# A change to a kernel

A Trainium2 kernel in raw Bass. Each change is traced through the code before it is run; then its result is given, and at the end why.

## The inputs

The reference program's inputs, by name, type and shape:

~~~text
L0_attn_x: float32 [2, 1024, 128]
L0_attn_Wq: float32 [128, 128]
L0_attn_bq: float32 [128]
L0_attn_Wk: float32 [128, 128]
L0_attn_bk: float32 [128]
L0_attn_Wv: float32 [128, 128]
L0_attn_bv: float32 [128]
L0_attn_Wp: float32 [128, 128]
L0_attn_bp: float32 [128]
L0_attn_rel_bias_table: float32 [32, 16]
L0_ffn_Wr: float32 [128, 8]
L0_ffn_norm_w: float32 [8, 128]
L0_ffn_Wg: float32 [8, 128, 256]
L0_ffn_Wu: float32 [8, 128, 256]
L0_ffn_Wd: float32 [8, 256, 128]
L0_ffn_f_norm: float32 [128]
L0_ffn_fWg: float32 [128, 64]
L0_ffn_fWu: float32 [128, 64]
L0_ffn_fWd: float32 [64, 128]
~~~

## The kernel

This version passes the check below. Parts that the changes do not touch are left out, as marked.

~~~python
from contextlib import ExitStack
import concourse.bass as bass
from concourse import mybir
F32 = mybir.dt.float32
BF16 = mybir.dt.bfloat16
U32 = mybir.dt.uint32
I32 = mybir.dt.int32
ALU = mybir.AluOpType
ACT = mybir.ActivationFunctionType
AX = mybir.AxisListType
P = 128
B, T, C = 2, 1024, 128
H, D = 16, 8
TPB = T // P
TT = B * TPB
HG = 4
NG = B * H // HG
CH = 4
NCH = TT // CH
CW = CH * P
NB = 32
NV = 3 * P
QK_ROWS = 9 * D
M_ROW = QK_ROWS
VW = 32
E_NUM, FF, F4, CAP = 8, 256, 64, 512
STACK_IN = 6 * 16
WARM_FIRST, WARM_STACK = 8, 8
NBUF = 3
PBUF = 4
ROW = C + 4
SCALE = float(D) ** -0.5
LN_EPS, RMS_EPS = 1e-5, 1e-6
FAR = 1.0e6
BIG = 3.0e38
UNITS = [(0, 0), (0, 1), (0, 2), (0, 3), (1, 0), (1, 4), (1, 1), (1, 5), (1, 2), (1, 6), (1, 3), (1, 7)]
NU = len(UNITS)
SUNITS = [(0, (0, 1, 2, 3))] + [(t, hs) for t in (1, 2, 3) for hs in ((0, 1), (2, 3))] \
    + [(t, (g,)) for t in (4, 5, 6, 7) for g in range(HG)]
AV_LAG = 3
AV_AT = [0, 3, 1, 0, 4, 4, 3, 2, 3, 4, 3, 2]
Y_AT = (10, 4)
S_AT = [0, 0, 2, 3, 5, 7, 12, 13, 18, 21, 24, 25, 28, 30, 32, 34, 38, 40, 41, 44, 46, 48, 50]
M_AT = 58
def first_col(qb, kt):
    return max(0, kt - CH * qb) * P
def near(qb, kt):
    lo, hi = max(kt, CH * qb), min(kt + 2, CH * qb + CH)
    return (lo - CH * qb) * P, (hi - CH * qb) * P, (lo - kt) * P
NEAR = [n for n, u in enumerate(UNITS) if near(*u)[0] < near(*u)[1]]
NN = len(NEAR)
def s_offset(t, k):
    return k * (t + 1) * P if t < 2 else k * 512
SPANS = [(0, TPB), (TPB, TT)]
SPAN_ENDS = {end // CH - 1: i for i, (_, end) in enumerate(SPANS)}
SPAN_STARTS = {first: i for i, (first, _) in enumerate(SPANS)}
TOKENS_AT = {0: [("A", 0), ("A", 1)], 1: [("B", 0), ("B", 1)], 5: [("C", 0), ("C", 1)], 6: [("D", 0)],
             9: [("A", 2), ("X", 0), ("E", 0)], 10: [("NEAR", 10)], 11: [("NEAR", 11), ("B", 2)]}
LAST_NEAR = [10, 11]
TOKENS_LAST = [("A", 3), ("B", 3), ("F", 0), ("F", 1), ("C", 2), ("C", 3), ("D", 1), ("X", 1), ("E", 1),
               ("F", 2), ("F", 3), ("G", 0), ("G", 1), ("G", 2), ("G", 3)]
def exp_plan(last):
    out = []
    for u in range(NU):
        back = -1 if u < AV_LAG else 0
        tile = (u - AV_LAG) % NU
        items = [("ST", u, g) for g in range(HG)]
        av = [("AV", tile, back)]
        if tile == NU - 1 or tile == CH - 1:
            av.append(("EVAC", 1 if tile == NU - 1 else 0, back))
        items[AV_AT[u]:AV_AT[u]] = av
        if u == Y_AT[1]:
            items.append(("Y", 1, -1))
        if u == Y_AT[0] - 2 * last:
            items.append(("Y", 0, 0))
        out += items
    return out
def plan(prev, do_s, do_t, last):
    out = []
    for n, item in enumerate(exp_plan(last) + [None]):
        if do_s:
            out += [("S", su) for su in range(len(SUNITS)) if S_AT[su] == n]
            if n == M_AT:
                out.append(("M",))
        if item and do_t and (prev or item[0] == "ST" or item[-1] == 0):
            out.append(item)
        if last and item and item[0] == "ST" and item[2] == HG - 1:
            out += TOKENS_AT.get(item[1], [])
    if last:
        out += [("AV", t, 0) for t in range(NU - AV_LAG, NU)] + [("EVAC", 1, 0), ("Y", 1, 0)]
    return out
def positive(v):
    return not isinstance(v, int) or v > 0
def layer_kernel(nc, x, Wq, bq, Wk, bk, Wv, bv, Wp, bp, table, Wr, norm_w, Wg, Wu, Wd, f_norm,
                 fWg, fWu, fWd, c_wide, c_onehot, c_mask, c_rows, c_ones, out):
    ctx = ExitStack()
    with ctx:
        def sb(name, shape, dt=F32):
            return ctx.enter_context(nc.sbuf_tensor(name, shape, dt))
        def sem(name):
            return ctx.enter_context(nc.semaphore(name))
        q_parts = nc.dram_tensor("q_parts", [NG, 3, D, HG * T], BF16, kind="Internal")
        k_parts = nc.dram_tensor("k_parts", [NG, 3, D, HG * T], BF16, kind="Internal")
        g_vec = nc.dram_tensor("g_vec", [H, P, NV], F32, kind="Internal")
        r_vec = nc.dram_tensor("r_vec", [H, P, NV], BF16, kind="Internal")
        slots = nc.dram_tensor("slots", [E_NUM * CAP, ROW], F32, kind="Internal")
        ps_slot = ctx.enter_context(nc.psum_tensor("ps_slot", [P, 2, 1024], F32))
        ps_st = ctx.enter_context(nc.psum_tensor("ps_st", [P, 3, 512], F32))
        ps_av = ctx.enter_context(nc.psum_tensor("ps_av", [P, 512], F32))
        wide = sb("wide", [P, 2 * T + 4 * P + E_NUM + TT])
        cos_t, sin_t = wide[:, 0:T], wide[:, T:2 * T]
        ident = wide[:, 2 * T:2 * T + P]
        below = wide[:, 2 * T + P:2 * T + 2 * P]
        swap = wide[:, 2 * T + 2 * P:2 * T + 4 * P]
        expert_no = wide[:, 2 * T + 4 * P:2 * T + 4 * P + E_NUM]
        token_no = wide[:, 2 * T + 4 * P + E_NUM:2 * T + 4 * P + E_NUM + TT]
        onehot = sb("onehot", [NB, 2 * NV])
        vmask = sb("vmask", [H, 2, NV])
        tab = sb("tab", [NB, H])
        ident_b = sb("ident_b", [P, P], BF16)
        below_b = sb("below_b", [P, P], BF16)
        ones_b = sb("ones_b", [P, P], BF16)
        x_sb = sb("x_sb", [P, TT, C])
        w_attn = sb("w_attn", [P, 8, C])
        bcol = sb("bcol", [P, 2])
        bcol_perm = sb("bcol_perm", [P, 4])
        bv_row = sb("bv_row", [P, C])
        bp_row = sb("bp_row", [P, C])
        stats = sb("stats", [P, TT, 6])
        mv = sb("mv", [P, TT, 2])
# ... lines 131 to 136 left out
        f_all = sb("f_all", [P, H * 2 * P])
        b_all = sb("b_all", [P, H * 2 * P], BF16)
# ... lines 139 to 157 left out
        g_sb = y_raw[0:H, 0, 0:NV]
        r_sb = y_raw[0:H, 1, 0:NV // 2].bitcast(BF16)
# ... lines 160 to 166 left out
        def stack_floats(st, buf, n):
            return st[:, buf, :, :].rearrange("p g t -> p (g t)").bitcast(F32).rearrange("p (e f) -> p e f", e=n)
        wg_all, wu_all = stack_floats(q_stack, 2, E_NUM), stack_floats(k_stack, 2, E_NUM)
        wd_all = stack_floats(k_stack, 0, 2 * E_NUM)
        def col(i, n=1):
            return small[:, i * TT:(i + n) * TT].rearrange("p (t k) -> p t k", k=n)
# ... lines 173 to 200 left out
        const_b = sem("const_b")
# ... lines 202 to 217 left out
        v_ps = sem("v_ps")
        v_done = sem("v_done")
        bswap_ps = sem("bswap_ps")
        bswap_sb = sem("bswap_sb")
        vec_ps = sem("vec_ps")
        vec_exp = sem("vec_exp")
        vec_done = sem("vec_done")
        vec_out = sem("vec_out")
        toep_in = sem("toep_in")
        xb_done = sem("xb_done")
        stack_in = [sem(f"stack_in{i}") for i in range(NBUF)]
        factors_in = [sem(f"factors_in{i}") for i in range(NBUF)]
        slot_full = sem("slot_full")
        slot_used = sem("slot_used")
        scores = sem("scores")
        exp_done = sem("exp_done")
        near_done = sem("near_done")
        last_near_done = sem("last_near_done")
        av_done = sem("av_done")
# ... lines 237 to 241 left out
        mrows_in = sem("mrows_in")
# ... lines 243 to 282 left out
        block = ctx.enter_context(nc.Block())
        def step_args(i):
            return [(2 + 3 * i + j, (2 + j) % NBUF, i + (2 + j) // NBUF) for j in range(3)]
        def slot_base(s):
            if isinstance(s, int) and s < 2:
                return 24 * s
            return 26 * s - 3
        def base_parity(s):
            return slot_base(s) % 2 if isinstance(s, int) else 1
        def load_tiles(eng, dst, vec):
            src = bass.AP(tensor=vec, offset=P - 1, ap=[[NV - 1, P], [P * NV, H], [1, 2 * P]])
            eng.dma_start(dst[:, :].rearrange("p (h c) -> p h c", h=H), src).then_inc(toep_in, 16)
        def load_group(eng, dst, src, n, buf, sems):
            w = HG * 2 * P
            eng.dma_start(dst[:, buf, :, :].rearrange("p g c -> p (g c)"),
                          src[:, bass.ds((n % (H // HG)) * w, w)]).then_inc(sems[buf], 16)
        @block.sync
        def _(sp):
            for c in range(NCH):
                sp.dma_start(x_sb[:, c * CH:(c + 1) * CH, :], x_tiles[:, c * CH:(c + 1) * CH, :]).then_inc(x_in[c], 16)
# ... lines 303 to 305 left out
            def store_parts(c):
                for i, dst in enumerate((q_parts, k_parts)):
                    sp.wait_ge(part_lo, 2 * c + i + 1)
                    for a in range(3):
                        n0, tok = (c // 2) * 4, (c % 2) * CW
                        ap = bass.AP(tensor=dst, offset=(n0 * 3 + a) * HG * D * T + tok,
                                     ap=[[3 * HG * D * T, 4], [T, HG * D], [1, CW]])
                        sp.dma_start(ap, part_f[i][c % 2][:, a, :]).then_inc(parts_out[i][c % 2], 16)
            sp.dma_start(bp_row[:, :], bass.AP(tensor=bp.tensor, offset=0, ap=[[0, P], [1, C]])).then_inc(late_in, 16)
            sp.dma_start(e_norm[:, :], norm_w.rearrange("e h -> h e"), allow_slow_non_contiguous=True).then_inc(late_in, 16)
            sp.dma_start(router[:, :], Wr[:, :]).then_inc(late_in, 16)
            sp.dma_start(fn_col[:, :], f_norm.rearrange("(p a) -> p a", a=1)).then_inc(late_in, 16)
            sp.dma_start(fw[:, 0:F4], fWg[:, :]).then_inc(fw_in, 16)
            sp.dma_start(fw[:, F4:2 * F4], fWu[:, :]).then_inc(fw_in, 16)
            sp.dma_start(fw[0:F4, 2 * F4:2 * F4 + C], fWd[:, :]).then_inc(fw_in, 16)
            def store_vector(dst, vec):
                src = bass.AP(tensor=vec.tensor, offset=vec.offset, ap=[list(vec.ap[0]), [0, P], [1, NV]])
                sp.dma_start(dst[:, :, :], src).then_inc(vec_out, 16)
            sp.wait_ge(vec_done, 2)
            store_vector(r_vec, r_sb)
            sp.wait_ge(zeroed, 2)
            sp.dma_start(k_stack[M_ROW:M_ROW + 3, :, :, :].rearrange("p a b c -> p (a b c)").bitcast(F32),
                         c_ones[0:3, :]).then_inc(ones_in, 16)
            sp.wait_ge(vec_out, 16)
            load_tiles(sp, b_all, r_vec)
            store_parts(0)
            store_parts(1)
            def load_stack(n, buf):
                for a in range(3):
                    sp.dma_start(q_stack[24 * a:24 * a + 24, buf, :, :].rearrange("p g t -> p (g t)"),
                                 bass.AP(tensor=q_parts, offset=n * (3 * HG * D * T) + a * (HG * D * T),
                                         ap=[[0, 3], [HG * T, D], [1, HG * T]])).then_inc(stack_in[buf], 16)
                sp.dma_start(k_stack[0:QK_ROWS, buf, :, :].rearrange("p g t -> p (g t)"),
                             bass.AP(tensor=k_parts, offset=n * (3 * HG * D * T),
                                     ap=[[0, 3], [HG * T, 3 * D], [1, HG * T]])).then_inc(stack_in[buf], 16)
                sp.dma_start(q_stack[M_ROW:M_ROW + 3, buf, :, :].rearrange("p g t -> p (g t)").bitcast(F32),
                             c_ones[3:6, 0:HG * T // 2]).then_inc(stack_in[buf], 16)
                load_group(sp, b_grp, b_all, n, buf, stack_in)
            for i in range(2):
                for j in range(2):
                    sp.wait_ge(parts_out[i][j], 1 * 48)
            sp.wait_ge(toep_in, 16)
            load_stack(0, 0)
            store_vector(g_vec, g_sb)
            load_stack(1, 1)
            store_parts(2)
            store_parts(3)
            for e in range(E_NUM):
                sp.dma_start(slots[e * CAP:(e + 1) * CAP, :], c_rows[:, :]).then_inc(init_out, 16)
            sp.dma_start(out[B * T:B * T + CAP, :], c_rows[:, 0:C]).then_inc(trash_out, 16)
            for i in range(2):
                for j in range(2):
                    sp.wait_ge(parts_out[i][j], 2 * 48)
            def step(s, buf, fill, more=True):
                if more:
                    if positive(48 * (s - 1)):
                        sp.wait_ge(near_done, NN * (s - 1))
                        sp.sem_inc(stack_free, 1)
                    load_stack((s + 1) % NG, (buf + 1) % NBUF)
                    load_group(sp, f_grp, f_all, s + 1, (buf + 1) % NBUF, factors_in)
                sp.wait_ge(mrows_sb, s + 1)
                sp.dma_start(q_stack[M_ROW:M_ROW + 3, buf, :, :].rearrange("a g (t p) -> a (g t) p", p=P),
                             max_rows[:, :]).then_inc(mrows_in, 16)
            step(0, 0, 0, more=False)
            sp.wait_ge(toep_in, 32)
            step(1, 1, 0)
            for s in range(2, NG):
                step(s, s % NBUF, s // NBUF, more=(s + 1 < NG))
            sp.wait_ge(near_done, NN * (NG - 1))
            for dst, src in ((wg_all, Wg), (wu_all, Wu)):
                sp.dma_start(dst, src.rearrange("e h f -> h e f")).then_inc(ew_in, 16)
            sp.dma_start(wd_all, Wd.rearrange("e (c p) h -> p (e c) h", p=P)).then_inc(ew_in, 16)
            def load_slots(e, i):
                src = slots[bass.ds(e * CAP, CAP), :].rearrange("(p j) c -> p j c", j=4)
                sp.dma_start(slot_in[i], src).then_inc(es_in[i], 16)
            sp.wait_ge(dispatched, 2 * TT * 16)
            load_slots(0, 0)
# ... lines 383 to 385 left out
            def more_slots(e, i):
                sp.wait_ge(ewt_done, 2 * (e - 1))
                sp.sem_inc(slots_free, 1)
                load_slots(e, i)
# ... lines 390 to 393 left out
        def _(pool):
            pool.memset(ones_b[:, :], 1.0).then_inc(const_b, 1)
            flat = [st[:, :, :, :].rearrange("p a b c -> p (a b c)").bitcast(F32) for st in (q_stack, k_stack)]
            pool.memset(flat[0], 0.0).then_inc(zeroed, 1)
            pool.wait_ge(w_in, 64)
            for i in range(2):
                src = w_attn[:, i, :].rearrange("p (n g d) -> p n d g", g=HG, d=D)
                plain = w_attn[:, 4 + i, :].rearrange("p (n d g) -> p n d g", g=HG, d=D)
                other = w_attn[:, 6 + i, :].rearrange("p (n d g) -> p n d g", g=HG, d=D)
                pool.tensor_copy(plain, src).then_inc(swapped, 1)
                for a in range(2):
                    d0, d1 = a * D // 2, (1 - a) * D // 2
                    pool.tensor_copy(other[:, :, d0:d0 + D // 2, :], src[:, :, d1:d1 + D // 2, :]).then_inc(swapped, 1)
            pool.memset(flat[1], 0.0).then_inc(zeroed, 1)
            pool.memset(v_grp[:, :, :, :, :], 0.0).then_inc(zeroed, 1)
# ... lines 409 to 424 left out
            def step(s, buf, fill, last=False):
                fbuf = (buf - 1) % NBUF
                pool.wait_ge(factors_in[fbuf], 16 * (fill + 1))
                for r, u in enumerate(NEAR):
                    if last and u in LAST_NEAR:
                        continue
                    qb, kt = UNITS[u]
                    lo, hi, fo = near(qb, kt)
                    pr = probs[:, u % PBUF, :, lo:hi]
                    pool.wait_ge(exp_done, 48 * (s - 1) + HG * (u + 1))
                    if fo == 0:
                        diag = probs[:, u % PBUF, :, lo:lo + P]
                        pool.sem_inc(tile_seen, 1)
                        pool.affine_select(out=diag, in_=diag, compare_op=ALU.is_ge, fill=0.0, base=0,
                                           pattern=[[0, HG], [1, P]], channel_multiplier=-1).then_inc(masked, 1)
                        pool.wait_ge(masked, TPB * (s - 1) + kt + 1)
                    pool.tensor_tensor(pr, pr, f_grp[:, fbuf, :, fo:fo + hi - lo], ALU.mult).then_inc(near_done, 1)
# ... lines 442 to 456 left out
            def add_rows(e, i):
                pool.wait_ge(eo_done, 5 * (e + 1))
                if positive(e):
                    pool.wait_ge(added, 64 * e)
                    pool.sem_inc(add_turn, 1)
                for j in range(4):
                    pool.indirect_dma_start(out[:, :], bass.IndirectOffsetOnAxis(ap=e_tok[:, i, j:j + 1], axis=0),
                                            e_out[i][:, j, :], None, bounds_check=B * T + CAP - 1,
                                            oob_is_err=True, compute_op=ALU.add).then_inc(added, 16)
# ... lines 466 to 472 left out
        def _(act):
            act.dma_start(wide[:, 2 * T:], c_wide[:, 2 * T:]).then_inc(c_in, 16)
            act.dma_start(bcol[:, 0:1], bq.rearrange("(p a) -> p a", a=1)).then_inc(c_in, 16)
            act.dma_start(bcol[:, 1:2], bk.rearrange("(p a) -> p a", a=1)).then_inc(c_in, 16)
            act.dma_start(onehot[:, :], c_onehot[:, :]).then_inc(t_in, 16)
            act.dma_start(tab[:, :], table[:, :]).then_inc(t_in, 16)
            act.dma_start(vmask[:, :, :], c_mask[:, :, :]).then_inc(t_in, 16)
            act.dma_start(wide[:, 0:2 * T], c_wide[:, 0:2 * T]).then_inc(rope_in, 16)
            act.dma_start(bv_row[:, :], bass.AP(tensor=bv.tensor, offset=0, ap=[[0, P], [1, C]])).then_inc(rope_in, 16)
            def copy_xnT(c):
                act.wait_ge(xnT_ps, c + 1)
                if c >= 2:
                    act.wait_ge(v_ps, c - 1)
                act.activation(xnT[c % 2], ps_av[:, :], ACT.Copy).then_inc(xnT_sb, 1)
            act.wait_ge(vec_ps, 2)
            act.activation(g_sb, ps_st[0:H, 1, 0:NV], ACT.Exp, scale=SCALE).then_inc(vec_exp, 1)
            copy_xnT(0)
            for c in range(NCH):
                for i in range(2):
                    act.wait_ge(rope_done, 2 * c + i + 1)
                    if c >= 2:
                        act.wait_ge(parts_out[i][c % 2], 48 * (c // 2))
                    act.activation(part_f[i][c % 2][:, 0, :], qk_f[i], ACT.Copy).then_inc(part_hi, 1)
                    if i == 0 and c + 1 < NCH:
                        copy_xnT(c + 1)
                for i in range(2):
                    act.wait_ge(rest_done, 2 * c + i + 1)
                    act.activation(part_f[i][c % 2][:, 1, :], qk_rest[i], ACT.Copy).then_inc(part_mid, 1)
            def copy_v(n, buf):
                act.activation(v_grp[:, buf, :, :, 0:D],
                               v_all[:, bass.ds(n, 1), :].rearrange("p a (t g d) -> p (a t) g d", g=HG, d=D),
                               ACT.Copy).then_inc(v_copied, 1)
            def token_exp(b):
                act.wait_ge(ex_ready, b + 1)
                part = col(16, 9)[:, SPANS[b][0]:SPANS[b][1], :]
                act.activation(part, part, ACT.Exp).then_inc(ex_done, 1)
            def step(s, buf, fill, prev=True, do_s=True, last=False):
                for what in plan(prev, do_s, True, last):
                    if what[0] == "X":
                        token_exp(what[1])
                    if what[0] == "M":
                        copy_v(s, buf)
                    if what[0] == "ST":
                        u, g = what[1:]
                        qb, kt = UNITS[u]
                        c0 = first_col(qb, kt)
                        if g == 0 and (u >= PBUF or positive(NU * (s - 1))):
                            act.wait_ge(av_done, NU * (s - 1) + u - PBUF + 1)
                        n = HG * u + g
                        act.wait_ge(scores, 48 * (s - 1) + n + 1)
                        act.activation(probs[:, u % PBUF, g, c0:512], ps_st[:, n % 3, c0:512], ACT.Exp,
                                       scale=SCALE).then_inc(exp_done, 1)
                    if what[0] == "EVAC":
                        qb, back = what[1:]
                        act.wait_ge(av_done, NU * (s + back) - (NU - 4 if qb == 0 else 0))
                        old = 2 * (s + back - 1) + (1 if qb else -1)
                        if positive(old):
                            act.wait_ge(y_rcp_done, old)
                        act.activation(y_raw[:, qb, :], ps_av[:, :], ACT.Copy).then_inc(y_evac, 1)
            act.wait_ge(vec_out, 32)
            load_tiles(act, f_all, g_vec)
            act.wait_ge(toep_in, 32)
            load_group(act, f_grp, f_all, 0, 0, factors_in)
            load_group(act, f_grp, f_all, 1, 1, factors_in)
            act.wait_ge(part_lo, 2 * NCH)
            for i in range(2):
                for j in range(2):
                    act.wait_ge(parts_out[i][j], 48 * NCH // 2)
            act.wait_ge(vec_out, 32)
            act.wait_ge(v_done, NCH)
            act.wait_ge(fixed, 1)
# ... lines 544 to 549 left out
            for kind, c in TOKENS_LAST:
                if kind == "X":
                    token_exp(c)
                elif kind == "F":
                    act.wait_ge(fgu_ps, c + 1)
                    if c >= 2:
                        act.wait_ge(f_act_done, c - 1)
                    act.activation(tmp_g[0:F4, c % 2, :], ps_st[0:F4, 2 * (c % 2), :], ACT.Gelu).then_inc(f_gelu, 1)
            def turned(e, i):
                act.wait_ge(eT_ps, e + 1)
                if positive(e - 1):
                    act.wait_ge(gu_ps, 2 * (e - 1))
                act.activation(slotT[i], ps_slot[:, 0, i * 512:(i + 1) * 512], ACT.Copy).then_inc(eT_sb, 1)
            def gelu(e, i):
                for c in range(2):
                    act.wait_ge(gu_ps, 2 * e + c + 1)
                    if positive(2 * e + c - 1):
                        act.wait_ge(e_gated, 2 * e + c - 1)
                    act.activation(tmp_g[:, c, :], ps_st[:, c, :], ACT.Gelu).then_inc(e_gelu, 1)
            act.wait_ge(f_act_done, NCH)
            for e in range(2):
                turned(e, e)
                gelu(e, e)
            with act.Fori(1, E_NUM // 2) as k:
                for i in range(2):
                    turned(2 * k + i, i)
                    gelu(2 * k + i, i)
        @block.tensor
        def _(pe):
            def keep_warm(n):
                some = wide[:, 2 * T:2 * T + 2 * P].bitcast(BF16)
                with pe.Fori(0, n):
                    pe.matmul(ps_av[:, :], ones_b[:, :], some, start=True, stop=True)
            pe.wait_ge(c_in, 48)
            pe.wait_ge(const_b, 3)
            keep_warm(WARM_FIRST)
            pe.wait_ge(t_in, 48)
            for v in range(2):
                pe.matmul(ps_st[0:H, 1 + v, 0:NV], tab[:, :], onehot[:, v * NV:(v + 1) * NV],
                          start=True, stop=True).then_inc(vec_ps, 1)
            pe.wait_ge(c_in, 48)
            for i in range(2):
                mm = pe.matmul(ps_st[:, 0, 2 * i:2 * i + 2], swap[:, i * P:(i + 1) * P], bcol[:, :], start=True, stop=True)
            mm.then_inc(bswap_ps, 1)
            pe.wait_ge(swapped, 6)
            pe.wait_ge(bswap_sb, 1)
            def turn_xn(c):
                pe.wait_ge(xn_done, CH * (c + 1))
                if c >= 1:
                    pe.wait_ge(xnT_sb, c)
                for t in range(CH):
                    mm = pe.transpose(ps_av[:, t * P:(t + 1) * P], xn[c % 2][:, t, :], ident)
                mm.then_inc(xnT_ps, 1)
            turn_xn(0)
            for c in range(NCH):
# ... lines 605 to 615 left out
                for t in range(CH):
                    mm = pe.matmul(ps_st[:, 0, t * P:(t + 1) * P], xnT[c % 2][:, t * P:(t + 1) * P], w_attn[:, 2, :],
                                   start=True, stop=True)
                mm.then_inc(v_ps, 1)
            def s_unit(s, buf, k, slot, su):
                t, heads = SUNITS[su]
                w = (t + 1) * P
                if positive(k - 1):
                    pe.wait_ge(slot_used, k - 1)
                for j, g in enumerate(heads):
                    o = s_offset(t, j)
                    b0 = max(0, (t - 1) * P)
                    for lo in range(0, w, 512):
                        hi = min(w, lo + 512)
                        nlo, nhi = max(lo, b0), hi
                        pe.matmul(ps_slot[:, slot, o + lo:o + hi], q_stack[:, buf, g, t * P:(t + 1) * P],
                                  k_stack[:, buf, g, lo:hi], start=True, stop=(nlo >= nhi))
                        if nlo < nhi:
                            f0 = nlo - (t - 1) * P
                            mm = pe.matmul(ps_slot[:, slot, o + nlo:o + nhi], ident_b[:, :],
                                           b_grp[:, buf, g, f0:f0 + nhi - nlo], start=False, stop=True)
                mm.then_inc(slot_full, 1)
            unit_at = {}
            def token_unit(what, k, slot):
                kind, c = what
                unit_at[what] = k
                pe.wait_ge(slot_used, k - 1)
                if kind == "A":
                    if c >= 2:
                        pe.wait_ge(slot_used, unit_at["Y", c % 2] + 1)
                    for t in range(CH):
                        mm = pe.transpose(ps_slot[:, slot, t * P:(t + 1) * P],
                                          y_all[:, c * CH + t, :, :].rearrange("p a c -> p (a c)"), ident)
                elif kind == "B":
                    pe.wait_ge(slot_used, unit_at["A", c] + 1)
                    for t in range(CH):
# ... lines 652 to 664 left out
                else:
# ... lines 666 to 670 left out
                    for t in range(1, end):
                        lo = max(first, t)
                        mm = pe.matmul(ps_slot[:, slot, (lo - first) * E_NUM:w], ones_b[:, :],
                                       sel_b[:, (lo - t) * E_NUM:(end - t) * E_NUM], start=False, stop=(t == end - 1))
                mm.then_inc(slot_full, 1)
            def step(s, buf, fill, prev=True, do_s=True, do_t=True, last=False):
                tbuf = (buf - 1) % NBUF
# ... lines 678 to 681 left out
                for what in plan(prev, do_s, do_t, last):
# ... lines 683 to 694 left out
                    elif what[0] == "AV":
# ... lines 696 to 699 left out
                        n = s - 1 + back
                        if last and back == 0 and u in LAST_NEAR:
                            pe.wait_ge(last_near_done, LAST_NEAR.index(u) + 1)
                        elif u in NEAR:
                            pe.wait_ge(near_done, NN * n + NEAR.index(u) + 1)
                        else:
                            pe.wait_ge(exp_done, 48 * n + HG * (u + 1))
                        if u in (0, 4) and positive(2 * n + (u == 4)):
                            pe.wait_ge(y_evac, 2 * n + (1 if u == 4 else 0))
                        if u == 0:
                            pe.wait_ge(v_copied, n + 1)
                        for g in range(HG):
                            mm = pe.matmul(ps_av[32 * g:32 * g + VW, c0:512], v_grp[:, vb, kt, g, :],
                                           probs[:, u % PBUF, g, c0:512], start=(u in (0, 4)), stop=(u in (3, 11)),
                                           skip_group_check=True)
                        mm.then_inc(av_done, 1)
                    elif what[0] == "S":
                        s_unit(s, buf, k + n_slot, (slot + n_slot) % 2, what[1])
                        n_slot += 1
                    elif what[0] == "Y":
                        qb, back = what[1:]
                        if last and back == 0:
                            unit_at["Y", qb] = k + n_slot
                        pe.wait_ge(y_evac, 2 * (s - 1 + back) + qb + 1)
                        pe.wait_ge(slot_used, k + n_slot - 1)
                        for t in range(CH):
                            mm = pe.transpose(ps_slot[:, (slot + n_slot) % 2, t * P:(t + 1) * P],
                                              y_raw[:, qb, t * P:(t + 1) * P], ident)
                        mm.then_inc(slot_full, 1)
                        n_slot += 1
                    elif what[0] in "ABCDE":
                        token_unit(what, k + n_slot, (slot + n_slot) % 2)
                        n_slot += 1
                    elif what[0] == "M":
                        pe.wait_ge(msplit, 4 * (s + 1))
                        pe.wait_ge(slot_used, k + n_slot - 1)
                        pe.transpose(ps_slot[0:3 * HG * TPB, (slot + n_slot) % 2, 0:P // 2].bitcast(BF16),
                                     max_parts[:, :, :].rearrange("p a n -> p (a n)"), ident_b[:, :]).then_inc(slot_full, 1)
                        n_slot += 1
                return k + n_slot
            pe.wait_ge(rope_half, 4 * NCH)
            pe.wait_ge(v_done, NCH)
            pe.wait_ge(vec_done, 2)
            pe.wait_ge(ones_in, 16)
            pe.wait_ge(xnT_sb, NCH)
            keep_warm(WARM_STACK)
            step(0, 0, 0, prev=False, do_t=False)
            step(1, 1, 0, prev=False)
            with pe.Fori(0, 2) as i:
                for a in step_args(i):
                    step(*a)
            k = step(NG, NG % NBUF, 0, do_s=False, last=True)
            for what in TOKENS_LAST:
                kind, c = what
                if kind == "F":
                    if c == 0:
                        pe.wait_ge(fw_done, 1)
# ... lines 757 to 764 left out
                elif kind == "G":
                    pe.wait_ge(slot_used, k)
                    pe.wait_ge(f_act_done, c + 1)
                    for t in range(CH):
                        tile = c * CH + t
                        mm = pe.matmul(ps_slot[:, tile // 8, (tile % 8) * C:(tile % 8 + 1) * C],
                                       f_act[c][0:F4, t * P:(t + 1) * P], fw[0:F4, 2 * F4:2 * F4 + C],
                                       start=True, stop=True)
                    mm.then_inc(f_ps, 1)
                elif kind != "X":
                    token_unit(what, k, k % 2)
                    k += 1
            def turn(e, i, n):
                pe.wait_ge(es_in[i], 16 * (n + 1))
                if positive(e - 1):
                    pe.wait_ge(eT_sb, e - 1)
                for j in range(4):
                    mm = pe.transpose(ps_slot[:, 0, i * 512 + j * P:i * 512 + (j + 1) * P], slot_in[i][:, j, 0:C], ident)
                mm.then_inc(eT_ps, 1)
            def gate_up(e, i):
                pe.wait_ge(eT_sb, e + 1)
                pe.wait_ge(ew_done, 2 * (e + 1))
                for c in range(2):
                    if positive(2 * e + c - 1):
                        pe.wait_ge(e_gated, 2 * e + c - 1)
                    pe.matmul(ps_st[:, c, :], wgu[i][:, c * P:(c + 1) * P], slotT[i], start=True, stop=True)
                    up = ps_st[:, 2, :] if c == 0 else ps_av[:, :]
                    pe.matmul(up, wgu[i][:, FF + c * P:FF + (c + 1) * P], slotT[i], start=True,
                              stop=True).then_inc(gu_ps, 1)
            def down(e, i):
                pe.wait_ge(e_gated, 2 * (e + 1))
                for j in range(4):
                    for c in range(2):
                        mm = pe.matmul(ps_slot[:, 1, i * 512 + j * C:i * 512 + (j + 1) * C],
                                       gated[i][:, c, j * P:(j + 1) * P],
                                       wd_all[:, bass.ds(2 * e + c, 1), :].rearrange("p a c -> p (a c)"),
                                       start=(c == 0), stop=(c == 1))
                mm.then_inc(eo_ps, 1)
            pe.wait_ge(base_done, TT // 2)
            turn(0, 0, 0)
# ... lines 805 to 812 left out
                turn(2 * k + 3, 1, k + 1)
                down(2 * k + 1, 1)
            gate_up(E_NUM - 1, 1)
            down(E_NUM - 2, 0)
            down(E_NUM - 1, 1)
        @block.vector
        def _(dve):
            dve.wait_ge(c_in, 48)
            dve.tensor_copy(ident_b[:, :], ident).then_inc(const_b, 1)
            dve.tensor_copy(below_b[:, :], below).then_inc(const_b, 1)
            own = [0]
            def after(ins):
                own[0] += 1
                ins.then_inc(in_order, 1)
                dve.wait_ge(in_order, own[0])
            def rsqrt(dst, v, t):
                after(dve.tensor_scalar(dst.bitcast(U32), v.bitcast(U32), 1, None, ALU.logical_shift_right))
                after(dve.tensor_scalar(dst.bitcast(I32), dst.bitcast(I32), -1.0, float(0x5F3759DF), ALU.mult, ALU.add))
                for _ in range(3):
                    after(dve.tensor_tensor(t, dst, dst, ALU.mult))
                    after(dve.scalar_tensor_tensor(out=t, in0=t, scalar=-0.5, in1=v, op0=ALU.mult, op1=ALU.mult))
                    after(dve.scalar_tensor_tensor(out=dst, in0=t, scalar=1.5, in1=dst, op0=ALU.add, op1=ALU.mult))
            stat_count = [0]
            def norm_stats(src, tiles):
                for t in tiles:
                    dve.bn_stats(stats[:, t, :], src[:, t, :]).then_inc(st_done, 1)
                stat_count[0] += len(tiles)
                dve.wait_ge(st_done, stat_count[0])
                for t in tiles:
                    dve.bn_aggr(mv[:, t, :], stats[:, t, :]).then_inc(mv_done, 1)
                dve.wait_ge(mv_done, stat_count[0])
            def first_norm(tiles):
                norm_stats(x_sb, tiles)
                r, n = slice(tiles[0], tiles[-1] + 1), len(tiles)
                after(dve.tensor_scalar(newton[:, 0, 0:n], mv[:, r, 1], LN_EPS, None, ALU.add))
                rsqrt(rstd[:, 0, r], newton[:, 0, 0:n], newton[:, 1, 0:n])
            def normalise(c):
                if c >= 2:
                    dve.wait_ge(xnT_ps, c - 1)
                for t in range(CH):
                    tile = c * CH + t
                    dve.tensor_scalar(xn[c % 2][:, t, :], x_sb[:, tile, :], mv[:, tile, 0:1], rstd[:, 0, tile:tile + 1],
                                      ALU.subtract, ALU.mult).then_inc(xn_done, 1)
# ... lines 856 to 861 left out
            dve.wait_ge(t_in, 48)
            dve.tensor_tensor(g_sb, g_sb, vmask[:, 0, :], ALU.mult).then_inc(vec_done, 1)
            dve.tensor_tensor(r_sb, ps_st[0:H, 2, 0:NV], vmask[:, 1, :], ALU.add).then_inc(vec_done, 1)
            dve.wait_ge(bswap_ps, 1)
            dve.tensor_copy(bcol_perm[:, :], ps_st[:, 0, 0:4]).then_inc(bswap_sb, 1)
            dve.wait_ge(x_in[2], 16)
            dve.wait_ge(x_in[3], 16)
# ... lines 869 to 871 left out
            for c in range(NCH):
# ... lines 873 to 891 left out
                dve.tensor_tensor(dst, ps_st[:, 0, :].rearrange("p (t n c) -> p t n c", t=CH, n=4),
                                  bass.AP(tensor=bv_row, offset=0, ap=[[C, P], [0, CH], [HG * D, 4], [1, HG * D]]),
                                  ALU.add).then_inc(v_done, 1)
            def step(s, buf, fill, prev=True, do_s=True, do_t=True, last=False):
                k, slot = slot_base(s), base_parity(s)
                n_slot, n_max = 0, 0
                for what in plan(prev, do_s, do_t, last):
# ... lines 899 to 940 left out
                    else:
# ... lines 942 to 944 left out
                        dve.wait_ge(slot_full, k + n_slot + 1)
                        dve.reciprocal(y_rcp[:, qb, :, :], src[:, :, :, D]).then_inc(y_rcp_done, 1)
                        dve.wait_ge(y_rcp_done, 2 * n + qb + 1)
                        hg = n % (H // HG)
# ... lines 949 to 955 left out
            def wide_col(a, n):
                return bass.AP(tensor=a.tensor, offset=a.offset, ap=[list(d) for d in a.ap[:-1]] + [[0, n]])
            RATIO, RINV, RMS, W1, W2, KEEP, S1, OVF, IDX1, IDX2, POS1, POS2, O1, O2, SUM = range(15)
            EXPS, ONE1, ONE2, LG = 16, 25, 33, 41
            def token_unit(what, k, slot):
                kind, c = what
                src = ps_slot[:, slot, 0:CW]
                dve.wait_ge(slot_full, k + 1)
                if kind == "A":
                    dve.tensor_copy(yT[c % 2], src).then_inc(slot_used, 1)
                elif kind == "B":
                    x_c = x_sb[:, c * CH:(c + 1) * CH, :]
                    dve.wait_ge(xb_done, 1)
                    dve.tensor_tensor(x_c, src.rearrange("p (t c) -> p t c", t=CH), x_c, ALU.add).then_inc(slot_used, 1)
                    dve.wait_ge(slot_used, k + 1)
                    norm_stats(x_sb, range(c * CH, (c + 1) * CH))
                    if c in SPAN_ENDS:
                        second_norm(*SPANS[SPAN_ENDS[c]])
                elif kind == "C":
                    dve.tensor_copy(uT[:, c * CW:(c + 1) * CW], src).then_inc(slot_used, 1)
                elif kind == "D":
                    choose(c, k, ps_slot[:, slot, 0:(SPANS[c][1] - SPANS[c][0]) * E_NUM])
                else:
                    positions(c, k, ps_slot[:, slot, 0:(SPANS[c][1] - SPANS[c][0]) * E_NUM])
            def second_norm(first, end):
                r, n = slice(first, end), end - first
                v, t = newton[:, 0:2, 0:n], newton[:, 2:4, 0:n]
                dve.tensor_scalar(v[:, 0, :], mv[:, r, 1], LN_EPS, None, ALU.add)
                after(dve.tensor_scalar(v[:, 1, :], mv[:, r, 1], 1.0 + RMS_EPS, LN_EPS * RMS_EPS, ALU.mult, ALU.add))
                rsqrt(rstd[:, :, r], v, t)
                for i in range(first, end):
                    dve.tensor_scalar(u_rows[:, i, 0:C], x_sb[:, i, :], mv[:, i, 0:1], rstd[:, 1, i:i + 1],
                                      ALU.subtract, ALU.mult).then_inc(u_done, 1)
                rinv = small[:, RINV * TT:(RINV + 1) * TT][:, r]
                after(dve.tensor_tensor(t[:, 0, :], rstd[:, 0, r], rstd[:, 1, r], ALU.mult))
                after(dve.tensor_tensor(rinv, t[:, 0, :], v[:, 1, :], ALU.mult))
            def views(b):
                r = slice(*SPANS[b])
                return (lambda i: small[:, i * TT:(i + 1) * TT][:, r],
                        lambda i: small[:, i * TT:(i + 1) * TT][:, r].rearrange("p (t a) -> p t a", a=1),
                        lambda i: col(i, 8)[:, r, :])
# ... lines 997 to 1070 left out
            def arr(i):
                return small[:, i * TT:(i + 1) * TT]
            def arr3(i):
                return small[:, i * TT:(i + 1) * TT].rearrange("p (t a) -> p t a", a=1)
            def fallback_act(c):
                dve.wait_ge(f_gelu, c + 1)
                up = ps_st[0:F4, 1, :] if c % 2 == 0 else ps_av[0:F4, :]
                dve.tensor_tensor(f_act[c][0:F4, :], tmp_g[0:F4, c % 2, :], up, ALU.mult).then_inc(f_act_done, 1)
# ... lines 1079 to 1094 left out
            def fold_norm(e, i):
                if positive(e - 1):
                    dve.wait_ge(gu_ps, 2 * (e - 1))
                for half, src in ((0, wg_all), (1, wu_all)):
                    dve.tensor_scalar(wgu[i][:, half * FF:(half + 1) * FF],
                                      src[:, bass.ds(e, 1), :].rearrange("p a f -> p (a f)"),
                                      e_norm[:, bass.ds(e, 1)], None, ALU.mult).then_inc(ew_done, 1)
            def weights_of_rows(e, i, n):
                dve.wait_ge(es_in[i], 16 * (n + 1))
# ... lines 1104 to 1116 left out
            def gate(e, i):
                for c in range(2):
                    dve.wait_ge(e_gelu, 2 * e + c + 1)
                    up = ps_st[:, 2, :] if c == 0 else ps_av[:, :]
                    dve.tensor_tensor(gated[i][:, c, :], tmp_g[:, c, :], up, ALU.mult).then_inc(e_gated, 1)
            def scale_rows(e, i):
                dve.wait_ge(eo_ps, e + 1)
                if positive(e - 1):
                    dve.wait_ge(added, 64 * (e - 1))
                dve.tensor_copy(e_tok[:, i, :], e_row_tok[:, i, :]).then_inc(eo_done, 1)
                for j in range(4):
                    dve.tensor_scalar(e_out[i][:, j, :], ps_slot[:, 1, i * 512 + j * C:i * 512 + (j + 1) * C], e_wt[:, i, 2, j:j + 1], None,
                                      ALU.mult).then_inc(eo_done, 1)
# ... lines 1130 to 1155 left out
def shape_constants():
    import math
    import numpy as np
    inv = (1.0 / np.float32(10000.0) ** (np.arange(0, D, 2, dtype=np.float32) / np.float32(D))).astype(np.float32)
    ang = np.arange(T, dtype=np.float32)[None, :] * inv[:, None]
    d_of = (np.arange(P) % (HG * D)) // HG
    ang = ang[d_of % (D // 2)]
    sign = np.where(d_of < D // 2, -1.0, 1.0)[:, None]
    k, m = np.arange(P)[:, None], np.arange(P)[None, :]
    head = m // (HG * D) * HG + m % HG
    d_m = (m % (HG * D)) // HG
    plain, swap = k == head * D + d_m, k == head * D + (d_m + D // 2) % D
    wide = np.concatenate([np.cos(ang), np.sin(ang) * sign, k == m, k < m, plain, swap,
                           np.broadcast_to(np.arange(E_NUM), (P, E_NUM)),
                           np.arange(TT)[None, :] * P + k], axis=1).astype(np.float32)
    def bucket(n):
        big = 16 + int(math.log(max(n, 1) / 16) / math.log(8) * 16) if n >= 16 else n
        return min(big, NB - 1)
    onehot = np.zeros((NB, 2, NV), np.float32)
    mask = np.zeros((H, 2, NV), np.float32)
    for y in range(NV):
        for v, n in ((0, y - (P - 1)), (1, 2 * P - 1 - y)):
            if n >= 0:
                onehot[bucket(n), v, y] += 1
                onehot[NB - 1, v, y] -= 1
                mask[:, v, y] = 1 - v
            else:
                mask[:, v, y] = -1e30 * v
    rows = np.zeros((CAP, ROW), np.float32)
# ... lines 1185 to 1189 left out
_INS = ["L0_attn_x", "L0_attn_Wq", "L0_attn_bq", "L0_attn_Wk", "L0_attn_bk", "L0_attn_Wv", "L0_attn_bv",
        "L0_attn_Wp", "L0_attn_bp", "L0_attn_rel_bias_table", "L0_ffn_Wr", "L0_ffn_norm_w", "L0_ffn_Wg",
        "L0_ffn_Wu", "L0_ffn_Wd", "L0_ffn_f_norm", "L0_ffn_fWg", "L0_ffn_fWu", "L0_ffn_fWd"]
def kernel(**inputs):
# ... lines 1194 to 1199 left out
    for name, a in [(n, inputs[n]) for n in _INS] + list(shape_constants().items()):
        a = _np.ascontiguousarray(a)
        arrays[f"in_{name}_dram"] = a
        args.append(nc.dram_tensor(f"in_{name}_dram", a.shape, _mybir.dt.from_np(a.dtype), kind="ExternalInput").ap())
    args.append(nc.dram_tensor("out_0_dram", (B * T + CAP, C), _mybir.dt.float32, kind="ExternalOutput").ap())
# ... lines 1205 to 1208 left out
~~~

## The check

Each version is built for the chip and then run in the instruction-level simulator with its race detector on. The run must end, and the outputs must be finite and agree with the reference within bounds. A version can fail by a data race, a semaphore race, a deadlock, NaN or inf, wrong values, a read of memory that it has not written, or a refusal by the build. The simulator fills memory that was never written with NaN and refuses most reads of bytes that still belong to an earlier tile. The race detector takes semaphore waits and drains, with what follows from them, as order. Queue order serves between TensorE's matmuls and transposes, except in the row-tile case below; on another engine it does not order a compute instruction's write after an earlier compute instruction's read, whatever the distance. It also counts as data races, when nothing orders them, two engines on one PSUM bank and 32-partition quadrant, reads included; two matmuls from different row tiles of one tiling mode into one bank and quadrant; and two Pool instructions in which different Q7 cores both read or both write the same 16 partitions, the cores being counted from each operand's start partition. A wait on an engine's compute instruction covers its earlier compute instructions. Most reads of SBUF or PSUM bytes last written under another tensor's name are refused, padding included.

## Change 1, to the kernel above

~~~diff
--- before.py
+++ after.py
@@ -57,6 +57,7 @@
 TOKENS_AT = {0: [("A", 0), ("A", 1)], 1: [("B", 0), ("B", 1)], 5: [("C", 0), ("C", 1)], 6: [("D", 0)],
              9: [("A", 2), ("X", 0), ("E", 0)], 10: [("NEAR", 10)], 11: [("NEAR", 11), ("B", 2)]}
 LAST_NEAR = [10, 11]
+N_FLIP = H * 2 * P // 512
 TOKENS_LAST = [("A", 3), ("B", 3), ("F", 0), ("F", 1), ("C", 2), ("C", 3), ("D", 1), ("X", 1), ("E", 1),
                ("F", 2), ("F", 3), ("G", 0), ("G", 1), ("G", 2), ("G", 3)]
 def exp_plan(last):
@@ -82,6 +83,8 @@
             out += [("S", su) for su in range(len(SUNITS)) if S_AT[su] == n]
             if n == M_AT:
                 out.append(("M",))
+        if n % 6 == 5 and n // 6 < N_FLIP and not do_t:
+            out.append(("FLIP", n // 6))
         if item and do_t and (prev or item[0] == "ST" or item[-1] == 0):
             out.append(item)
         if last and item and item[0] == "ST" and item[2] == HG - 1:
@@ -101,23 +104,25 @@
             return ctx.enter_context(nc.semaphore(name))
         q_parts = nc.dram_tensor("q_parts", [NG, 3, D, HG * T], BF16, kind="Internal")
         k_parts = nc.dram_tensor("k_parts", [NG, 3, D, HG * T], BF16, kind="Internal")
-        g_vec = nc.dram_tensor("g_vec", [H, P, NV], F32, kind="Internal")
-        r_vec = nc.dram_tensor("r_vec", [H, P, NV], BF16, kind="Internal")
+        g_vec = nc.dram_tensor("g_vec", [H, NV], F32, kind="Internal")
+        r_vec = nc.dram_tensor("r_vec", [H, NV], BF16, kind="Internal")
         slots = nc.dram_tensor("slots", [E_NUM * CAP, ROW], F32, kind="Internal")
         ps_slot = ctx.enter_context(nc.psum_tensor("ps_slot", [P, 2, 1024], F32))
         ps_st = ctx.enter_context(nc.psum_tensor("ps_st", [P, 3, 512], F32))
         ps_av = ctx.enter_context(nc.psum_tensor("ps_av", [P, 512], F32))
-        wide = sb("wide", [P, 2 * T + 4 * P + E_NUM + TT])
+        wide = sb("wide", [P, 2 * T + 5 * P + E_NUM + TT])
         cos_t, sin_t = wide[:, 0:T], wide[:, T:2 * T]
         ident = wide[:, 2 * T:2 * T + P]
         below = wide[:, 2 * T + P:2 * T + 2 * P]
         swap = wide[:, 2 * T + 2 * P:2 * T + 4 * P]
-        expert_no = wide[:, 2 * T + 4 * P:2 * T + 4 * P + E_NUM]
-        token_no = wide[:, 2 * T + 4 * P + E_NUM:2 * T + 4 * P + E_NUM + TT]
+        flip = wide[:, 2 * T + 4 * P:2 * T + 5 * P]
+        expert_no = wide[:, 2 * T + 5 * P:2 * T + 5 * P + E_NUM]
+        token_no = wide[:, 2 * T + 5 * P + E_NUM:2 * T + 5 * P + E_NUM + TT]
         onehot = sb("onehot", [NB, 2 * NV])
         vmask = sb("vmask", [H, 2, NV])
         tab = sb("tab", [NB, H])
         ident_b = sb("ident_b", [P, P], BF16)
+        flip_b = sb("flip_b", [P, P], BF16)
         below_b = sb("below_b", [P, P], BF16)
         ones_b = sb("ones_b", [P, P], BF16)
         x_sb = sb("x_sb", [P, TT, C])
@@ -224,6 +229,8 @@
         vec_done = sem("vec_done")
         vec_out = sem("vec_out")
         toep_in = sem("toep_in")
+        flip_ps = sem("flip_ps")
+        flip_sb = sem("flip_sb")
         xb_done = sem("xb_done")
         stack_in = [sem(f"stack_in{i}") for i in range(NBUF)]
         factors_in = [sem(f"factors_in{i}") for i in range(NBUF)]
@@ -289,8 +296,10 @@
             return 26 * s - 3
         def base_parity(s):
             return slot_base(s) % 2 if isinstance(s, int) else 1
+        def flip_bank(j):
+            return ps_st[:, j % 4, :] if j % 4 < 3 else ps_av[:, :]
         def load_tiles(eng, dst, vec):
-            src = bass.AP(tensor=vec, offset=P - 1, ap=[[NV - 1, P], [P * NV, H], [1, 2 * P]])
+            src = bass.AP(tensor=vec, offset=0, ap=[[1, P], [NV, H], [1, 2 * P]])
             eng.dma_start(dst[:, :].rearrange("p (h c) -> p h c", h=H), src).then_inc(toep_in, 16)
         def load_group(eng, dst, src, n, buf, sems):
             w = HG * 2 * P
@@ -318,16 +327,15 @@
             sp.dma_start(fw[:, 0:F4], fWg[:, :]).then_inc(fw_in, 16)
             sp.dma_start(fw[:, F4:2 * F4], fWu[:, :]).then_inc(fw_in, 16)
             sp.dma_start(fw[0:F4, 2 * F4:2 * F4 + C], fWd[:, :]).then_inc(fw_in, 16)
-            def store_vector(dst, vec):
-                src = bass.AP(tensor=vec.tensor, offset=vec.offset, ap=[list(vec.ap[0]), [0, P], [1, NV]])
-                sp.dma_start(dst[:, :, :], src).then_inc(vec_out, 16)
             sp.wait_ge(vec_done, 2)
-            store_vector(r_vec, r_sb)
+            for dst, vec in ((r_vec, r_sb), (g_vec, g_sb)):
+                sp.dma_start(dst[:, :], vec).then_inc(vec_out, 16)
+            sp.wait_ge(vec_out, 32)
+            load_tiles(sp, b_all, r_vec)
+            load_tiles(sp, f_all, g_vec)
             sp.wait_ge(zeroed, 2)
             sp.dma_start(k_stack[M_ROW:M_ROW + 3, :, :, :].rearrange("p a b c -> p (a b c)").bitcast(F32),
                          c_ones[0:3, :]).then_inc(ones_in, 16)
-            sp.wait_ge(vec_out, 16)
-            load_tiles(sp, b_all, r_vec)
             store_parts(0)
             store_parts(1)
             def load_stack(n, buf):
@@ -344,9 +352,8 @@
             for i in range(2):
                 for j in range(2):
                     sp.wait_ge(parts_out[i][j], 1 * 48)
-            sp.wait_ge(toep_in, 16)
+            sp.wait_ge(toep_in, 32)
             load_stack(0, 0)
-            store_vector(g_vec, g_sb)
             load_stack(1, 1)
             store_parts(2)
             store_parts(3)
@@ -367,7 +374,7 @@
                 sp.dma_start(q_stack[M_ROW:M_ROW + 3, buf, :, :].rearrange("a g (t p) -> a (g t) p", p=P),
                              max_rows[:, :]).then_inc(mrows_in, 16)
             step(0, 0, 0, more=False)
-            sp.wait_ge(toep_in, 32)
+            sp.wait_ge(flip_sb, N_FLIP)
             step(1, 1, 0)
             for s in range(2, NG):
                 step(s, s % NBUF, s // NBUF, more=(s + 1 < NG))
@@ -529,9 +536,10 @@
                         if positive(old):
                             act.wait_ge(y_rcp_done, old)
                         act.activation(y_raw[:, qb, :], ps_av[:, :], ACT.Copy).then_inc(y_evac, 1)
-            act.wait_ge(vec_out, 32)
-            load_tiles(act, f_all, g_vec)
-            act.wait_ge(toep_in, 32)
+            for j in range(N_FLIP):
+                act.wait_ge(flip_ps, j + 1)
+                act.activation(f_all[:, j * 512:(j + 1) * 512], flip_bank(j), ACT.Copy).then_inc(flip_sb, 1)
+            act.wait_ge(flip_sb, N_FLIP)
             load_group(act, f_grp, f_all, 0, 0, factors_in)
             load_group(act, f_grp, f_all, 1, 1, factors_in)
             act.wait_ge(part_lo, 2 * NCH)
@@ -581,7 +589,7 @@
                 with pe.Fori(0, n):
                     pe.matmul(ps_av[:, :], ones_b[:, :], some, start=True, stop=True)
             pe.wait_ge(c_in, 48)
-            pe.wait_ge(const_b, 3)
+            pe.wait_ge(const_b, 4)
             keep_warm(WARM_FIRST)
             pe.wait_ge(t_in, 48)
             for v in range(2):
@@ -632,7 +640,7 @@
                                   k_stack[:, buf, g, lo:hi], start=True, stop=(nlo >= nhi))
                         if nlo < nhi:
                             f0 = nlo - (t - 1) * P
-                            mm = pe.matmul(ps_slot[:, slot, o + nlo:o + nhi], ident_b[:, :],
+                            mm = pe.matmul(ps_slot[:, slot, o + nlo:o + nhi], flip_b[:, :],
                                            b_grp[:, buf, g, f0:f0 + nhi - nlo], start=False, stop=True)
                 mm.then_inc(slot_full, 1)
             unit_at = {}
@@ -713,6 +721,11 @@
                                            probs[:, u % PBUF, g, c0:512], start=(u in (0, 4)), stop=(u in (3, 11)),
                                            skip_group_check=True)
                         mm.then_inc(av_done, 1)
+                    elif what[0] == "FLIP":
+                        j = what[1]
+                        if j >= 4:
+                            pe.wait_ge(flip_sb, j - 3)
+                        pe.matmul(flip_bank(j), flip, f_all[:, j * 512:(j + 1) * 512], start=True, stop=True).then_inc(flip_ps, 1)
                     elif what[0] == "S":
                         s_unit(s, buf, k + n_slot, (slot + n_slot) % 2, what[1])
                         n_slot += 1
@@ -740,10 +753,12 @@
             pe.wait_ge(rope_half, 4 * NCH)
             pe.wait_ge(v_done, NCH)
             pe.wait_ge(vec_done, 2)
+            pe.wait_ge(toep_in, 32)
             pe.wait_ge(ones_in, 16)
             pe.wait_ge(xnT_sb, NCH)
             keep_warm(WARM_STACK)
             step(0, 0, 0, prev=False, do_t=False)
+            pe.wait_ge(flip_sb, N_FLIP)
             step(1, 1, 0, prev=False)
             with pe.Fori(0, 2) as i:
                 for a in step_args(i):
@@ -819,6 +834,7 @@
         def _(dve):
             dve.wait_ge(c_in, 48)
             dve.tensor_copy(ident_b[:, :], ident).then_inc(const_b, 1)
+            dve.tensor_copy(flip_b[:, :], flip).then_inc(const_b, 1)
             dve.tensor_copy(below_b[:, :], below).then_inc(const_b, 1)
             own = [0]
             def after(ins):
@@ -1165,7 +1181,7 @@
     head = m // (HG * D) * HG + m % HG
     d_m = (m % (HG * D)) // HG
     plain, swap = k == head * D + d_m, k == head * D + (d_m + D // 2) % D
-    wide = np.concatenate([np.cos(ang), np.sin(ang) * sign, k == m, k < m, plain, swap,
+    wide = np.concatenate([np.cos(ang), np.sin(ang) * sign, k == m, k < m, plain, swap, k + m == P - 1,
                            np.broadcast_to(np.arange(E_NUM), (P, E_NUM)),
                            np.arange(TT)[None, :] * P + k], axis=1).astype(np.float32)
     def bucket(n):
~~~

### Trace

1. Hunks in order.
 - `N_FLIP = H * 2 * P // 512` is 8.
 - `plan` emits `("FLIP", j)` when `not do_t`.
 - `g_vec` and `r_vec` shrink to `[H, NV]`.
 - `wide` grows by P columns, with a `flip` view. `expert_no` and `token_no` shift, and `flip_b` is new.
 - Semaphores `flip_ps` and `flip_sb` are new.
 - `flip_bank` covers the three `ps_st` banks and `ps_av`. `load_tiles` uses a plain overlapping source.
 - SP stores both vectors and loads both tiles early, then waits `toep_in` 32 before `load_stack(0, 0)`. Before `step(1, 1, 0)` it waits `flip_sb`.
 - ACT replaces its `f_all` load with eight copies.
 - PE changes the `const_b` wait to 4, `ident_b` to `flip_b` in `s_unit`, adds the FLIP branch, and adds waits on `toep_in` and `flip_sb`.
 - DVE adds a copy into `flip_b`. The host constant adds `k + m == P - 1`.

2. Does the new address give the same table? The old source starts at 127 with partition step NV-1 over rows of pitch NV, so partition p held vec[h][127 - p + c]. The new source gives raw[p, h, c] = vec[h][p + c], with highest index 127 + 255 = 382, below 384. A matmul with `flip` as stationary gives out[q] = sum over p of flip[p, q] * raw[p] = raw[127 - q], that is vec[h][127 - q + c], equal to the old value. `f_all` is flipped in place in eight column blocks. `b_all` stays raw, and its printed consumer in `s_unit` multiplies by `flip_b`, which flips there. The zeros times the -1e30 mask stay finite. The values agree.

3. Is the flip matrix where it is read? The concatenation puts it after `swap`, whose two halves end at 2T+4P. `flip` is 2T+4P to 2T+5P, and `expert_no` follows at 2T+5P. ACT's `wide[:, 2 * T:]` DMA loads it, `c_in` 48 is awaited by PE and DVE, and `a.shape` takes the shape from the array. This closes, apart from left-out lines that could address `wide` directly.

4. `const_b` increments are one on Pool for `ones_b` and three on DVE (`ident_b`, `flip_b`, `below_b`), total 4. The PE wait of 4 is the full total, so no mixture of increments can meet it early. `s_unit` reads `flip_b` long after it.

5. Vector stores: `dst[:, :]` is [16, 384], and `g_sb` and `r_sb` (192 floats viewed as 384 bf16) match it, with dtypes F32 and BF16 unchanged, so no cast is needed on SP. `vec_done` 2 follows both DVE writes. `vec_out` 32 is awaited in full before either load reads DRAM, which the DMA page of the Trainium skill requires, since a queue does not order a dependent DMA. ACT keeps its later `act.wait_ge(vec_out, 32)` before EVAC can overwrite `y_raw`.

6. FLIP placement. `exp_plan(False)` has 48 ST, 12 AV, 2 EVAC and 2 Y, so 64 items plus None, n = 0..64. FLIP falls at n = 5, 11, ..., 47, eight times. Only `step(0, ..., do_t=False)` emits it on PE. ACT's `plan(prev, do_s, True, last)` never does.

7. Bank hand-off by hand.
 - j = 0, 1, 2, 3 use `ps_st` 0, 1, 2 and `ps_av` with no reuse wait.
 - j = 4 waits `flip_sb` 1, the completion of copy 0 from bank 0. j = 7 waits 4, the copy out of `ps_av`.
 - ACT waits `flip_ps` j+1 before reading.
 - The write to `f_all[:, j * 512:(j + 1) * 512]` follows the matmul that read it; the neighbouring matmul reads other columns.
 Each fp32 output has 512 columns, one bank, start and stop both true. Operands are fp32 in SBUF and the output is PSUM. ACT reads PSUM and writes fp32 SBUF. All are legal.

8. Are the four banks free at j = 0? Bank 0 last held v and earlier the bias swap: `v_done` NCH and `bswap_sb` are awaited. Banks 1 and 2 held the vector products: `vec_done` 2 follows the Exp, through `g_sb`, and the DVE add. `ps_av` held the transposes: `xnT_sb` NCH is awaited, and `keep_warm` is TensorE in the same queue. The rope products sit in left-out lines, with `rope_half` 4*NCH awaited before step 0. On what is printed, no foreign reader remains.

9. After the flips, step 1 writes `ps_st` and `ps_av` again. `pe.wait_ge(flip_sb, N_FLIP)` precedes `step(1, 1, 0, prev=False)`, so all eight ACT reads are complete.

10. Readers of `f_all`: ACT's `load_group(act, f_grp, f_all, 0, ...)` follows its own `flip_sb` 8 wait, needed because issue is not completion. SP first loads `f_grp` for group 2 in `step(1, 1, 0)`, after its `flip_sb` 8 wait. Later loads inherit that.

11. Could a cycle form? SP's early waits need `vec_done`, which needs table inputs, PE's first matmuls, ACT's Exp and the DVE multiply; none needs stored parts. Then `store_parts(0)` and `(1)` free ACT's chunks 2 and 3 as before. PE's step 0 needs flips 0 to 3 copied before j = 4 to 7; ACT is past its chunk loop and waits only on `flip_ps`. SP's `step(0)` waits `mrows_sb`, whose M unit at n = 58 comes after FLIP 7 at n = 47, and PE reaches it because ACT copies without needing SP's `mrows_in`. ACT's `load_group` waits nothing from step 1. No cycle is seen.

12. Early `f_all` load: formerly it followed ACT's chunk loop; now it may run during that loop. If a left-out view used `f_all` as rope scratch, the write would race. `f_all` is printed as its own tensor, and lines 139 to 157 are not shown, so this stays open without evidence.

13. DVE's `step` also takes `do_t` and walks `plan`, and its final printed branch is `else:` with `qb` in it. Whether FLIP is filtered before that branch lies in lines 899 to 940, left out. ST, AV and EVAC must be skipped there somehow. A skip written as a list of ignored kinds would let FLIP fall into the Y code; a list of handled kinds would not. Not decidable here.

14. Space: `wide` grows 512 bytes and `flip_b` adds 256 bytes per partition, small, and the total cannot be formed. Two semaphores are added.

15. Weighing. No printed line shows a fault. The unseen risks are DVE's dispatch of FLIP and possible scratch use of `f_all`. The riskiest printed access is the in-place flip of `f_all`, closed by `act.wait_ge(flip_ps, j + 1)` and by the `flip_sb` waits before each reader. The forecast is a pass.

Verdict before the run: it passes the check (chance of passing: 76 in 100).

### Result

The version passed the check.

## Why change 1 passed

A near version failed with a data race:

~~~text
PsumBankConflict: PSUM bank conflict (core 0): PE WRITE(ps_st) and the earlier Activation READ(ps_st) both use PSUM bank 4, partitions 0-31, and nothing orders them: the earlier instruction is Activation instruction #34 and engine PE is only synchronized with Activation instructions through #33.
Prior Instruction I-901 : ACT Activation wait:S[flip_ps]>=5 out=[dt.float32@f_all_set+2048:[[4096, 128], [1, 512]]] in=[dt.float32@ps_st_set:[[1536, 128], [1, 512]], 0, 1, 0] func=ActivationFunctionType.Copy  update:S[flip_sb]++1
[cut]
~~~

From that version to this one:

~~~diff
--- before.py
+++ after.py
@@ -759,4 +759,5 @@
             keep_warm(WARM_STACK)
             step(0, 0, 0, prev=False, do_t=False)
+            pe.wait_ge(flip_sb, N_FLIP)
             step(1, 1, 0, prev=False)
             with pe.Fori(0, 2) as i:
~~~

The flips borrow the three `ps_st` banks and `ps_av` through `flip_bank(j)`, which attention then reuses. The weak point is their return to PE. Inside the flips, `pe.wait_ge(flip_sb, j - 3)` runs only for `j >= 4`; at j = 7 it asks for 4, so PE knows only that copies 0 to 3 are complete. Copies 4 to 7, one per bank, are covered by `pe.wait_ge(flip_sb, N_FLIP)` before `step(1, 1, 0, prev=False)`.

The near version differs only by lacking that line. Its message names an ACT read that waits `flip_ps` at 5 and writes `f_all` at element 2048 = 4 × 512. That is copy 4, out of `ps_st` bank 0, which the message calls PSUM bank 4. PE is ordered only through ACT instruction #33, consistent with copy 3. The message does not print the PE instruction; it is likely the first score matmul of step 1.

The deciding rule is in the message and in the Trainium skill's PSUM page: two engines may not use one bank and quadrant unordered. The in-place flip also holds: each copy follows its matmul through `flip_ps`, and both engines that call `load_group` on `f_all` wait `flip_sb` 8 first.

On a chip. No chip run of this version is shown, and a pass in the simulator leaves that open.

The trace in hindsight. The forecast was right, and for the right cause. Step 9 decided it, with the `flip_sb` wait before step 1; step 7 supplied the count, since j = 7 waits 4 and leaves copies 4 to 7 open. Recounted: 48 + 12 + 2 + 2 = 64 items, FLIP at n = 5 to 47, eight flips, highest vector index 382.



Steps 8, 12 and 13 leaned on left-out lines: the rope products, possible scratch use of `f_all`, and how DVE's `step` treats FLIP. The pass settles that none of these breaks the check, though the lines themselves remain unseen. Step 10 left unsaid that `pe.wait_ge(toep_in, 32)` orders the first flip after the raw load.

To carry over. When a change borrows PSUM banks for a rotating PE-to-ACT hand-off, count which copies the reuse waits leave uncovered at the end, one per bank here, and find the wait that covers them before PE next writes those banks.
